# A change to a kernel

A Trainium2 kernel in raw Bass. Each change is traced through the code before it is run; then its result is given, and at the end why.

## The inputs

The reference program's inputs, by name, type and shape:

~~~text
L0_attn_x: float32 [4, 1024, 256]
L0_attn_miu_x: float32 [1, 1, 256]
L0_attn_lam: float32 [5, 1, 1, 256]
L0_attn_A: float32 [256, 160]
L0_attn_Bp: float32 [5, 32, 256]
L0_attn_td_miu: float32 [1, 1, 256]
L0_attn_tdA: float32 [256, 64]
L0_attn_tdB: float32 [64, 256]
L0_attn_u: float32 [4, 64]
L0_attn_Wk: float32 [256, 256]
L0_attn_Wv: float32 [256, 256]
L0_attn_Wr: float32 [256, 256]
L0_attn_Wo: float32 [256, 256]
L0_attn_Wg1: float32 [256, 160]
L0_attn_Wg2: float32 [160, 256]
L0_attn_gamma: float32 [256]
L0_attn_beta: float32 [256]
L0_ffn_Wr: float32 [256, 8]
L0_ffn_br: float32 [8]
L0_ffn_W1: float32 [8, 256, 512]
L0_ffn_b1: float32 [8, 512]
L0_ffn_W2: float32 [8, 512, 256]
L0_ffn_b2: float32 [8, 256]
~~~

## The kernel

This version passes the check below. Parts that the changes do not touch are left out, as marked.

~~~python
from contextlib import ExitStack
import numpy as np
import concourse.bass as bass
from concourse import mybir
F32 = mybir.dt.float32
F32R = mybir.dt.float32r
I32 = mybir.dt.int32
U32 = mybir.dt.uint32
ALU = mybir.AluOpType
ACT = mybir.ActivationFunctionType
AX = mybir.AxisListType
P = 128
# ... lines 13 to 76 left out
def program(nc, io):
    with ExitStack() as ctx:
# ... lines 79 to 96 left out
        S = sb("S", [P, 2, UB * CC, P])
# ... lines 98 to 105 left out
        expert = sb("expert", [1, FT], I32)
# ... lines 107 to 111 left out
        R, K = (RK[:, 2 * COLS * k:2 * COLS * (k + 1)].rearrange("p (u c b n) -> p u c b n", u=2, c=CC, b=UB) for k in range(2))
# ... lines 113 to 146 left out
        s = {n: ctx.enter_context(nc.semaphore("s_" + n)) for n in (
            "cv cn c1 c2 w x0 x1 x2 x3 x4 x5 x6 x7 xk ck0 ck1 ck2 z_pool omx bn ag ve rs nm xna xnd xnp tr tc sc ws lg xx hm h hi lo "
            "four hg hf hc cx ls lgc lgt bst cst wvc ew1 ew2 "
            "step exp cnt cnb bw slot att ohp inv back srow drow ex "
# ... lines 151 to 183 left out
        before = w1s[:, 1, 1, :]
# ... lines 185 to 260 left out
        def tensor_program(pe):
            def ln_transpose(j):
# ... lines 263 to 267 left out
                elif j > 1:
# ... lines 269 to 287 left out
            def first_codes():
                pe.wait_ge(s["xx"], 1)
                pe.wait_ge(s["four"], 1)
                for g in range(NS):
                    if g == 2:
                        pe.wait_ge(s["tc"], NJ - 1)
                    elif g == 4:
# ... lines 295 to 342 left out
            def table(g):
                pe.wait_ge(s["att"], 3)
                pe.wait_ge(s["h"], NCH)
                pe.wait_ge(s["ohp"], g + 1)
                for t in range(8 * g, 8 * g + 8):
                    i1 = pe.matmul(FA[:, 0:2 * FT], at_row[:, t, :], at_tile[:, t, :], start=(t == 0), stop=(t == NT - 1))
                i1.then_inc(s["inv"])
            def mixed(u, c, n):
                q = seq(u, c)
                if n == 0:
                    if u:
                        pe.wait_ge(s["cr1"], CRN * (c + 1))
                    elif c:
# ... lines 356 to 363 left out
                elif n == 1:
                    if q:
                        pe.wait_ge(s["tg"], q)
                elif n == 2:
                    pe.wait_ge(s["m"], nth(u, c, 1))
                elif n == 3:
# ... lines 370 to 530 left out
                i1.then_inc(s["sm"])
            def gate_up(u, c):
                q = seq(u, c)
                pe.wait_ge(s["tg"], q + 1)
                pe.wait_ge(s[f"gr{u}"], GRN * (c + 1))
                if not q:
                    pe.wait_ge(s["gx"], 2)
                if c < NCH - 1:
                    pe.wait_ge(s["S_new"], q + 1)
                else:
                    pe.wait_ge(s["o"], q)
                for b in range(UB):
                    pe.matmul(BB[:, b * C:(b + 1) * C], tg[:, u, b * P:(b + 1) * P], wg2[:, :], start=(b == 0), stop=False)
                for b in range(UB):
                    i1 = pe.matmul(BB[:, b * C:(b + 1) * C], tgx[:, u, b * P:(b + 1) * P], wg2x[:, :], start=False, stop=(b == UB - 1))
                i1.then_inc(s["gg"])
            def gated_back(u, c):
                pe.wait_ge(s["z"], seq(u, c) + 1)
                for b in range(UB):
                    for cc in range(CC):
                        i1 = pe.transpose(Y[:, b * C + cc * P:b * C + (cc + 1) * P], z[:, b, cc * P:(cc + 1) * P], ident)
                i1.then_inc(s["zt"])
            def output(u, c):
                pe.wait_ge(s["zc"], seq(u, c) + 1)
                for b in range(UB):
                    for cc in range(CC):
                        i1 = pe.matmul(BB[:, b * C:(b + 1) * C], zT[:, b, cc * P:(cc + 1) * P], wo[:, cc, :], start=(cc == 0), stop=(cc == 1))
                i1.then_inc(s["om"])
            number = {}
            def tokens(f):
                pe.wait_ge(s[f"xs{f % 2}"], 16 * (f // 2 + 1))
                if f == 0:
                    pe.wait_ge(s["ex"], 1)
                    pe.wait_ge(s["back"], 1)
                else:
                    pe.wait_ge(s["fh"], f)
                for cc in range(CC):
                    i1 = pe.transpose(FA[:, cc * P:(cc + 1) * P], xs[:, f % 2, cc * P:(cc + 1) * P], ident)
                i1.then_inc(s["fxt"])
                number[f] = pe.value_load(expert[0:1, f:f + 1], min_val=0, max_val=E - 1)
            def hidden(f):
                pe.wait_ge(s["fx"], f + 1)
                if f:
                    pe.wait_ge(s["fy"], f)
                pe.wait_ge(s["fw"], f + 1)
                for k in range(HC):
                    for cc in range(CC):
                        i1 = pe.matmul(FB[:, k * P:(k + 1) * P], w1s[:, cc, k, :], xsT[:, cc, :], start=(cc == 0), stop=(cc == 1))
                i1.then_inc(s["fhm"])
            def down(f):
                pe.wait_ge(s["fh"], f + 1)
                if f == 0:
                    pe.wait_ge(s["ew2"], 128)
                for k in range(HC):
                    i1 = pe.matmul(FB[:, 0:C], hsT[:, k, :], w2[:, bass.ds(number[f] * (HC * C) + k * C, C)], start=(k == 0), stop=(k == HC - 1))
                i1.then_inc(s["fym"])
            def half(h):
                u, c = h % 2, h // 2
                fa, fb, fc = tiles_of(h)
                v = other(u, c)
                mixed(u, c + 1, 0)
# ... lines 592 to 597 stand in the diff
                    tokens(fa)
                    mixed(u, c + 1, 1)
                    key_back(u, c)
                    hidden(fa)
                    decay_down(u, c + 1)
                    state(u, c)
                mixed(u, c + 1, 2)
                read_out(u, c, 0)
                read_out(u, c, 1)
                decay_up(u, c + 1)
                if short(h):
                    state(u, c)
                first_levels(*v)
                if fa is not None:
                    down(fa)
                key(u, c + 1)
                if fb is not None:
                    tokens(fb)
                mixed(u, c + 1, 3)
                gate_up(u, c)
                value(u, c + 1)
                if fb is not None:
                    hidden(fb)
                middle_levels(*v)
                mixed(u, c + 1, 4)
                if fb is not None:
                    down(fb)
                if fc is not None:
                    tokens(fc)
                receptance(u, c + 1)
                if fc is not None:
                    hidden(fc)
                last_levels(*v)
                gated_back(u, c)
                gate_down(u, c + 1)
                if not short(h + 1):
                    output(u, c)
                if fc is not None:
                    down(fc)
            for j in range(NJ):
                ln_transpose(j)
                if j:
                    ln_logits(j - 1)
            first_codes()
            ln_logits(NJ - 1)
            codes(0)
            mixed(0, 0, 0)
            mixed(0, 0, 1)
            logits_back()
            pe.wait_ge(s["w"], 208)
            decay_down(0, 0)
            mixed(0, 0, 2)
            codes_of_tokens(0)
            decay_up(0, 0)
            codes_of_tokens(1)
            key(0, 0)
            mixed(0, 0, 3)
            codes_of_tokens(2, 3, 4)
            pe.wait_ge(s["wvc"], 1)
            value(0, 0)
            totals_back()
            mixed(0, 0, 4)
            receptance(0, 0)
            counts()
            mixed(1, 0, 0)
            codes(2)
            gate_down(0, 0)
            pe.wait_ge(s["ls"], 1)
            pe.wait_ge(s["step"], 6)
            first_levels(0, 0)
            mixed(1, 0, 1)
            codes(3)
            decay_down(1, 0)
            mixed(1, 0, 2)
            decay_up(1, 0)
            middle_levels(0, 0)
            key(1, 0)
            codes(4)
            mixed(1, 0, 3)
            value(1, 0)
            last_levels(0, 0)
            mixed(1, 0, 4)
            receptance(1, 0)
            codes(5)
            gate_down(1, 0)
            mixed(0, 1, 0)
            first_levels(1, 0)
            mixed(0, 1, 1)
            key_back(0, 0)
            codes(6)
            decay_down(0, 1)
            state(0, 0)
            mixed(0, 1, 2)
            read_out(0, 0, 0)
            read_out(0, 0, 1)
            codes(7)
            decay_up(0, 1)
            table(0)
            key(0, 1)
            mixed(0, 1, 3)
            table(1)
            middle_levels(1, 0)
            gate_up(0, 0)
            value(0, 1)
# ... lines 702 to 708 stand in the diff
            for h in range(1, NU - 2):
                half(h)
            c = NCH - 1
            first_levels(1, c)
            tokens(LAST[0])
            read_out(0, c, 0)
            read_out(0, c, 1)
            hidden(LAST[0])
            gate_up(0, c)
            middle_levels(1, c)
            down(LAST[0])
            tokens(LAST[1])
            hidden(LAST[1])
            last_levels(1, c)
            gated_back(0, c)
            down(LAST[1])
            tokens(LAST[2])
            read_out(1, c, 0)
            read_out(1, c, 1)
            output(0, c)
            hidden(LAST[2])
            gate_up(1, c)
            down(LAST[2])
            gated_back(1, c)
            output(1, c)
        def vector_program(dve):
            def moments(j):
                st, mv, rs, nm = moments_of(j)
                dve.wait_ge(s[f"x{j}"], 16)
                for t in range(4):
                    i1 = dve.bn_stats(st[:, t, :], xall[:, 4 * j + t, :])
                i1.then_inc(s["bn"])
                dve.wait_ge(s["bn"], j + 1)
                if j > 1:
                    dve.wait_ge(s["xna"], j - 1)
                    dve.wait_ge(s["xnp"], j - 1)
                for t in range(4):
                    i1 = dve.bn_aggr(mv[:, t, :], st[:, t, :])
                i1.then_inc(s["ag"])
                dve.wait_ge(s["ag"], j + 1)
                dve.tensor_scalar(rs, mv[:, :, 1], EPS_LN, None, ALU.add).then_inc(s["ve"])
            def normalise(j):
                st, mv, rs, nm = moments_of(j)
                dve.wait_ge(s["rs"], j + 1)
                dve.scalar_tensor_tensor(nm, mv[:, :, 0], -1.0, rs, ALU.mult, ALU.mult).then_inc(s["nm"])
                dve.tensor_scalar(xtok[:, 4 * j + 2, :], xall[:, 4 * j + 2, :], mv[:, 2, 0:1], rs[:, 2:3], ALU.subtract, ALU.mult).then_inc(s["xnd"])
            def shifted(c):
                for cc in range(CC):
                    dve.wait_ge(s["sc"], CC * (2 + STRIPS.index(c)) + cc + 1)
                    i1 = dve.scalar_tensor_tensor(codes_in(c, cc), tokens_of(c, cc, 0), cvec(MX, cc), codes_in(c, cc), ALU.mult, ALU.add)
                i1.then_inc(s["xx"])
            def shifted_half(u):
                for cc in range(CC):
                    dve.wait_ge(s["sc"], CC * u + cc + 1)
                    for b in range(UB):
                        own = half_of(codes_in(0, cc), u)[:, :, b, :]
                        i1 = dve.scalar_tensor_tensor(own, half_of(tokens_of(0, cc, 0), u)[:, :, b, :], cvec(MX, cc), own, ALU.mult, ALU.add)
                i1.then_inc(s["xx"])
            def first_low():
                for k, (b, at, step, s0, n) in enumerate(first_strips()):
                    dve.wait_ge(s["hc"], k + 1)
# ... lines 770 to 803 left out
            ex, oh, pre = (area(n) for n in range(3))
# ... lines 805 to 811 left out
            def less_maximum():
                dve.wait_ge(s["ls"], 1)
                step(1, dve.tensor_reduce(m1, Lg, AX.X, ALU.max))
                dve.tensor_tensor(ex, Lg, bcast(m1, E), ALU.subtract).then_inc(s["step"])
            def probabilities():
                dve.wait_ge(s["exp"], 1)
                step(3, dve.tensor_reduce(m1, ex, AX.X, ALU.add))
                dve.reciprocal(m1, m1).then_inc(s["step"])
            def largest():
                dve.wait_ge(s["step"], 4)
                dve.tensor_tensor(ex, ex, bcast(m1, E), ALU.mult).then_inc(s["ve"])
                dve.wait_ge(s["ve"], NJ + 1)
                dve.tensor_reduce(prob[:, :], ex, AX.X, ALU.max).then_inc(s["ve"])
                dve.wait_ge(s["ve"], NJ + 2)
                dve.tensor_tensor(oh, ex, bcast(prob[:, :], E), ALU.is_equal).then_inc(s["ve"])
# ... lines 827 to 864 left out
            def at_rows(g):
                iota = rout[:, IOTA:IOTA + P].rearrange("p (o n) -> p o n", o=1).broadcast_to([P, 8, P])
                dve.tensor_tensor(at_row[:, 8 * g:8 * g + 8, :], iota, bcast(placef[:, 1, 8 * g:8 * g + 8], P), ALU.is_equal).then_inc(s["ohp"])
            def table():
                dve.wait_ge(s["inv"], 4)
                dve.tensor_copy(of_row[:, :, :], FA[:, 0:2 * FT].rearrange("p (x f) -> p f x", x=2)).then_inc(s["back"])
            def rows_of_tiles():
                dve.wait_ge(s["back"], 1)
                dve.tensor_copy(src_row[:, :], of_row[:, :, 0]).then_inc(s["srow"])
                dve.scalar_tensor_tensor(spare[:, :], of_row[:, :, 0], 0.0, con[:, SPARE:SPARE + 1].broadcast_to([P, FT]), ALU.is_equal, ALU.mult).then_inc(s["drow"])
                dve.wait_ge(s["drow"], 1)
                dve.scalar_tensor_tensor(dst_row[:, :], of_row[:, :, 0], -1.0, spare[:, :], ALU.add, ALU.add).then_inc(s["drow"])
            def experts_of_tiles():
                tno = rout[0:1, TILE_NO:TILE_NO + FT * (E - 1)].rearrange("p (j e) -> p j e", e=E - 1)
                w2c = flat(res[0:1, 1, :, :])[:, 0:FT * (E - 1)].rearrange("p (j e) -> p j e", e=E - 1)
                ef = small[0:1, 0:FT]
                dve.wait_ge(s["slot"], 1)
                step(15, dve.tensor_tensor(w2c, tno, en[0:1, 0:E - 1].rearrange("p (o e) -> p o e", o=1).broadcast_to([1, FT, E - 1]), ALU.is_ge))
                step(16, dve.tensor_reduce(ef, w2c, AX.X, ALU.add))
                dve.tensor_copy(expert[:, :], ef).then_inc(s["ex"])
            def mixed(u, c, n):
# ... lines 886 to 891 left out
                elif n == 1:
                    if q:
                        dve.wait_ge(s["gm"], q)
                elif n == 2:
                    if q:
                        dve.wait_ge(s["vm"], q)
                elif n == 3:
# ... lines 899 to 918 left out
            def level(u, c, li):
# ... lines 920 to 925 left out
                elif q:
# ... lines 927 to 960 left out
                dve.tensor_tensor(k2, k2, bcast(tt[:, :, 1], B), ALU.mult)
                dve.tensor_tensor(totals(u, 2 * B), tt[:, :, 0], tt[:, :, 1], ALU.mult).then_inc(s["gr"])
            def levels(u, c, *of):
                for li in of:
                    level(u, c, li)
            def decay_state(u, c):
                q = seq(u, c)
                dve.wait_ge(s["y"], q + 1)
                dve.wait_ge(s["gr"], NGROW * (q + 1))
                tot_ = D[:, u, CHUNK_TOT:CHUNK_TOT + CC * UB]
                for h in range(H2):
                    rows = slice(HEAD * h, HEAD * (h + 1))
                    Sh = S[rows, u, :, HEAD * h:HEAD * (h + 1)].rearrange("p (b c) i -> p c b i", b=UB)
                    for cc in range(CC):
                        i1 = dve.tensor_tensor(Sh[:, cc], Sh[:, cc], bcast(tot_[rows, cc * UB:(cc + 1) * UB], HEAD), ALU.mult)
                i1.then_inc(s["S_dec"])
            def add_state(u, c):
                q = seq(u, c)
                dve.wait_ge(s["sm"], q + 1)
                dve.wait_ge(s["S_dec"], q + 1)
                for h in range(H2):
                    rows = slice(HEAD * h, HEAD * (h + 1))
                    Sh = S[rows, u, :, HEAD * h:HEAD * (h + 1)]
                    i1 = dve.tensor_tensor(Sh, Sh, heads(BB[rows, 0:UB * CC * HEAD]), ALU.add)
                i1.then_inc(s["S_new"])
            def variance(u, c):
                q = seq(u, c)
                dve.wait_ge(s["sq"], q + 1)
                dve.tensor_reduce(gv, heads(squared(u, c)), AX.X, ALU.add).then_inc(s["va"])
                dve.wait_ge(s["va"], q + 1)
                dve.tensor_scalar(gv, gv, 1.0 / HEAD, EPS_GN, ALU.mult, ALU.add).then_inc(s["gv"])
            def normed(u, c):
                q = seq(u, c)
                dve.wait_ge(s["gy"], q + 1)
                if c < NCH - 1:
                    dve.wait_ge(s["sm"], q + 1)
                dve.tensor_tensor(heads(flat(yn)), heads(Y[:, :]), bcast(gy, HEAD), ALU.mult).then_inc(s["yg"])
            def affine(u, c):
                q = seq(u, c)
                dve.wait_ge(s["yg"], q + 1)
                dve.tensor_tensor(yn[:, :, :], yn[:, :, :], gab[:, 0:1, :].broadcast_to([P, UB, C]), ALU.mult).then_inc(s["ym"])
                dve.wait_ge(s["ym"], q + 1)
                dve.tensor_tensor(yn[:, :, :], yn[:, :, :], gab[:, 1:2, :].broadcast_to([P, UB, C]), ALU.add).then_inc(s["yb"])
            def gated(u, c):
                q = seq(u, c)
                dve.wait_ge(s["gg"], q + 1)
                dve.wait_ge(s["yb"], q + 1)
                dve.tensor_tensor(flat(z), flat(yn), BB[:, :], ALU.mult).then_inc(s["z"])
            def gate_terms(u, c):
                dve.wait_ge(s["th"], seq(u, c) + 1)
                dve.tensor_tensor(ghl[:, u, 1, :].bitcast(F32R), tg[:, u, UN:UN + QT], ghl[:, u, 0, :], ALU.subtract).then_inc(s["tx"])
            def expert_out(f):
                dve.wait_ge(s["fym"], f + 1)
                dve.wait_ge(s["bp"], f + 1)
                if f > 1:
                    dve.wait_ge(s[f"ys{f % 2}"], 16 * (f // 2))
                dve.scalar_tensor_tensor(ys[:, f % 2, :], FB[:, 0:C], of_row[:, f, 1:2], b2t[:, f % 2, :], ALU.mult, ALU.add).then_inc(s["fy"])
            def half(h):
                u, c = h % 2, h // 2
                fa, fb, fc = tiles_of(h)
                v = other(u, c)
# ... lines 1022 to 1029 stand in the diff
                add_state(u, c)
                grow(*v, 1)
                levels(*v, 0)
                if fa is not None:
                    expert_out(fa)
                grow(*v, 2)
                key(u, c + 1)
                levels(*v, 1)
                variance(u, c)
                mixed(u, c + 1, 3)
                grow(*v, 4)
                added(u, c + 1, 3)
                normed(u, c)
                affine(u, c)
                grow(*v, 8)
                mixed(u, c + 1, 4)
                grow(*v, 16)
                if fb is not None:
                    expert_out(fb)
                levels(*v, 2, 3, 4)
                grow(*v, 32)
                added(u, c + 1, 4)
                gated(u, c)
                grow(*v, 64)
                levels(*v, 5, 6)
                if fc is not None:
                    expert_out(fc)
            dve.wait_ge(s["z_pool"], 1)
            dve.wait_ge(s["cv"], 16)
            dve.tensor_scalar(omx, vec[:, MX:MX + CC], -1.0, 1.0, ALU.mult, ALU.add).then_inc(s["omx"])
            moments(0)
            moments(1)
            for j in range(NJ):
                normalise(j)
                if j + 2 < NJ:
                    moments(j + 2)
            weights()
            shifted_half(0)
            centred()
            shifted_half(1)
            first_low()
            mixed(0, 0, 0)
            added(0, 0, 0)
            mixed(0, 0, 1)
            added(0, 0, 1)
            mixed(0, 0, 2)
            low_codes(0)
            added(0, 0, 2)
            logits()
            less_maximum()
            key(0, 0)
            probabilities()
            mixed(0, 0, 3)
            largest()
            added(0, 0, 3)
            low_codes(1)
            shifted(2)
            mixed(0, 0, 4)
            added(0, 0, 4)
            mixed(1, 0, 0)
            added(1, 0, 0)
            tiles_of_experts()
            low_codes(2)
            shifted(3)
            grow(0, 0, 1)
            dve.wait_ge(s["z_pool"], 3)
            levels(0, 0, 0)
            levels(0, 0, 1)
            grow(0, 0, 2)
            mixed(1, 0, 1)
            added(1, 0, 1)
            mixed(1, 0, 2)
            grow(0, 0, 4)
            low_codes(3)
            shifted(4)
            grow(0, 0, 8)
            added(1, 0, 2)
            levels(0, 0, 2, 3)
            grow(0, 0, 16)
            key(1, 0)
            levels(0, 0, 4)
            grow(0, 0, 32)
            mixed(1, 0, 3)
            added(1, 0, 3)
            low_codes(4)
            shifted(5)
            mixed(1, 0, 4)
            added(1, 0, 4)
            places()
            gate_terms(0, 0)
            grow(0, 0, 64)
            levels(0, 0, 5, 6)
            slots()
            low_codes(5)
            mixed(0, 1, 0)
            shifted(6)
            added(0, 1, 0)
            gate_terms(1, 0)
            mixed(0, 1, 1)
            shifted(7)
            added(0, 1, 1)
            mixed(0, 1, 2)
            places_of_tiles()
            low_codes(6)
            at_rows(0)
            at_rows(1)
            grow(1, 0, 1)
            low_codes(7)
            levels(1, 0, 0)
            levels(1, 0, 1)
            grow(1, 0, 2)
            added(0, 1, 2)
            decay_state(0, 0)
            grow(1, 0, 4)
# ... lines 1144 to 1153 stand in the diff
            affine(0, 0)
            added(0, 1, 4)
            gated(0, 0)
            levels(1, 0, 2, 3)
# ... lines 1158 to 1166 stand in the diff
                half(h)
            c = NCH - 1
            gate_terms(1, c)
            grow(1, c, 1)
            levels(1, c, 0, 1)
            grow(1, c, 2)
            grow(1, c, 4)
            variance(0, c)
            grow(1, c, 8)
            normed(0, c)
            levels(1, c, 2, 3)
            expert_out(LAST[0])
            grow(1, c, 16)
            levels(1, c, 4)
            grow(1, c, 32)
            affine(0, c)
            gated(0, c)
            grow(1, c, 64)
            levels(1, c, 5, 6)
            expert_out(LAST[1])
            variance(1, c)
            normed(1, c)
            affine(1, c)
            gated(1, c)
            expert_out(LAST[2])
        def scalar_program(act):
            def normalise(j):
                st, mv, rs, nm = moments_of(j)
                act.wait_ge(s["nm"], j + 1)
                for t in range(2):
                    i1 = act.activation(xtok[:, 4 * j + t, :], xall[:, 4 * j + t, :], ACT.Identity, bias=nm[:, t:t + 1], scale=rs[:, t:t + 1])
                i1.then_inc(s["xna"])
            def columns(j):
                act.wait_ge(s["tr"], j + 1)
                for cc in range(CC):
                    i1 = act.activation(xrow(j, 1)[:, cc, :], pair_of(j)[cc][:, :], ACT.Copy)
                i1.then_inc(s["tc"])
            def scaled(c):
                if c > 1:
                    act.wait_ge(s["hm"], c - 1)
                else:
                    act.wait_ge(s["xnd"], NJ)
                    act.wait_ge(s["xnp"], NJ)
                for cc in range(CC):
                    act.activation(codes_in(c, cc), tokens_of(c, cc, 1), ACT.Copy, scale=omx[:, cc:cc + 1]).then_inc(s["sc"])
            def scaled_half(u):
                act.wait_ge(s["tc"], NJ - 1 + u)
                act.wait_ge(s["xna"], NJ - 1)
                act.wait_ge(s["xnd"], NJ - 1)
                act.wait_ge(s["xnp"], NJ - 1)
                for cc in range(CC):
                    act.activation(half_of(codes_in(0, cc), u), half_of(tokens_of(0, cc, 1), u), ACT.Copy, scale=omx[:, cc:cc + 1]).then_inc(s["sc"])
            def weights_of_tokens(n):
                k, cc = n % 2, n // 2
                act.wait_ge(s["xna"], 2)
                act.wait_ge(s["xnd"], 2)
                act.wait_ge(s["xnp"], 2)
                act.activation(wAs[:, k, cc, :], wA[:, cc, :], ACT.Copy, scale=omx[:, cc:cc + 1] if k else cvec(MX, cc)).then_inc(s["ws"])
            def four_copies():
                act.wait_ge(s["c1"], 48)
                act.activation(wA4.rearrange("p a (o n) -> p a o n", n=LORA),
                               wA.rearrange("p c (g o n) -> p (c g) o n", g=NS, o=1).broadcast_to([P, CC * NS, 4, LORA]), ACT.Copy).then_inc(s["four"])
# ... lines 1229 to 1256 left out
            def exponentials():
                ex = flat(res[:, 0, :, :])[:, 0:256]
                act.wait_ge(s["step"], 2)
                act.activation(ex, ex, ACT.Exp).then_inc(s["exp"])
# ... lines 1261 to 1342 left out
                act.activation(squared(u, c), Y[:, :], ACT.Square).then_inc(s["sq"])
            def gated_back(u, c):
                act.wait_ge(s["zt"], seq(u, c) + 1)
                act.activation(flat(zT), Y[:, :], ACT.Copy).then_inc(s["zc"])
            def out(u, c):
                q = seq(u, c)
                act.wait_ge(s["om"], q + 1)
                if c:
                    act.wait_ge(s[f"st{u}"], 16 * c)
                act.activation(flat(res[:, u, :, :]), BB[:, :], ACT.Copy).then_inc(s["o"])
            def last_bias(f):
                act.wait_ge(s[f"b2{f % 2}"], 16 * (f // 2 + 1))
                if f == 0:
                    act.wait_ge(s["back"], 1)
                act.activation(b2t[:, f % 2, :], b2t[:, f % 2, :], ACT.Copy, scale=of_row[:, f, 1:2]).then_inc(s["bp"])
            def first_bias():
                act.wait_ge(s["ex"], 1)
                e = act.value_load(expert[0:1, 0:1], min_val=0, max_val=E - 1)
                act.dma_start(b2t[:, 0, :], io["b2"][bass.ds(e * C, C)].partition_broadcast(P)).then_inc(s["b20"], 16)
            number = {}
            def tokens(f):
                act.wait_ge(s["fxt"], f + 1)
                if f:
                    act.wait_ge(s["fhm"], f)
                act.activation(xsT[:, :, :].rearrange("p c n -> p (c n)"), FA[:, 0:C], ACT.Copy).then_inc(s["fx"])
                number[f] = act.value_load(expert[0:1, f:f + 1], min_val=0, max_val=E - 1)
            def weights(f):
                if f:
                    act.wait_ge(s["fhm"], f)
                else:
                    act.wait_ge(s["ew1"], 144)
                    act.wait_ge(s["ex"], 1)
                n = act.value_load(expert[0:1, f:f + 1], min_val=0, max_val=E - 1)
                act.activation(w1s[:, :, :, :].rearrange("p c k n -> p (c k n)"), w1[:, bass.ds(n * (CC * HID), CC * HID)], ACT.Copy).then_inc(s["fw"])
            def rectified(f):
                act.wait_ge(s["fhm"], f + 1)
                if f:
                    act.wait_ge(s["fym"], f)
                for k in range(HC):
                    i1 = act.activation(hsT[:, k, :], FB[:, k * P:(k + 1) * P], ACT.Relu, bias=b1c[:, bass.ds(number[f] * HC + k, 1)])
                i1.then_inc(s["fh"])
            def half(h):
                u, c = h % 2, h // 2
                fa, fb, fc = tiles_of(h)
                v = other(u, c)
                if short(h):
                    spread(u, c)
                    out((h - 1) % 2, (h - 1) // 2)
                    decay_down(u, c + 1)
                    key_back(u, c)
                else:
                    tokens(fa)
                    spread(u, c)
                    last_bias(fa)
                    key_back(u, c)
                    rectified(fa)
                    decay_down(u, c + 1)
                bonus(*v)
                if fa is not None:
                    weights(fa + 1)
                squares(u, c)
# ... lines 1404 to 1409 stand in the diff
                    last_bias(fb)
                saved(*v, 4)
                value(u, c + 1)
                if fb is not None:
                    rectified(fb)
                    weights(fb + 1)
                saved(*v, 16)
                if fc is not None:
                    tokens(fc)
                saved(*v, 32)
                if fc is not None:
                    last_bias(fc)
                receptance(u, c + 1)
                if fc is not None:
                    rectified(fc)
                gated_back(u, c)
                block(*v)
                if h == NU - 3:
                    bonus(u, c + 1)
                gate_down(u, c + 1)
                if h == NU - 3:
                    spread(*v)
                if fc is not None:
                    weights(fc + 1)
                if not short(h + 1):
                    out(u, c)
            act.dma_start(vec[:, :], io["vec"]).then_inc(s["cv"], 16)
            act.dma_start(con[:, :], io["con"]).then_inc(s["cn"], 16)
            for dst, src in ((wrt, io["Wr"].rearrange("(c p) n -> p c n", p=P)),
                             (wA, io["A"].rearrange("(c p) n -> p c n", p=P)), (brr[:, :], io["br"].partition_broadcast(P))):
                act.dma_start(dst, src).then_inc(s["c1"], 16)
            act.wait_ge(s["z_pool"], 1)
            act.activation(small[:, 60:61], mhalf, ACT.Identity)
            act.wait_ge(s["omx"], 1)
            for j in range(NJ):
                normalise(j)
                if j:
                    columns(j - 1)
                else:
                    four_copies()
                if 3 <= j < 3 + 2 * CC:
                    weights_of_tokens(j - 3)
            scaled_half(0)
            columns(NJ - 1)
            scaled_half(1)
            first_codes()
            logits_kept()
            codes(0)
            act.wait_ge(s["w"], 208)
            decay_down(0, 0)
            decay(0, 0)
            exponentials()
            codes(1)
            scaled(2)
            value(0, 0)
            totals_kept()
            receptance(0, 0)
            counted()
            bonus(0, 0)
            codes(2)
            scaled(3)
            gate_down(0, 0)
            saved(0, 0, 2)
            saved(0, 0, 4)
            codes(3)
            decay_down(1, 0)
            scaled(4)
            decay(1, 0)
            saved(0, 0, 16)
            saved(0, 0, 32)
            codes(4)
            scaled(5)
            value(1, 0)
            act.wait_ge(s["z_pool"], 4)
            block(0, 0)
            receptance(1, 0)
            bonus(1, 0)
            codes(5)
            scaled(6)
            gate_down(1, 0)
            spread(0, 0)
            key_back(0, 0)
            scaled(7)
            codes(6)
            decay_down(0, 1)
            squares(0, 0)
            codes(7)
            decay(0, 1)
            saved(1, 0, 2)
            saved(1, 0, 4)
            saved(1, 0, 16)
            value(0, 1)
            receptance(0, 1)
            gated_back(0, 0)
            saved(1, 0, 32)
# ... lines 1505 to 1511 stand in the diff
            tokens(LAST[0])
            last_bias(LAST[0])
            saved(1, c, 2)
            saved(1, c, 4)
            squares(0, c)
            rectified(LAST[0])
            weights(LAST[1])
            saved(1, c, 16)
            tokens(LAST[1])
            last_bias(LAST[1])
            saved(1, c, 32)
            rectified(LAST[1])
            block(1, c)
            gated_back(0, c)
            spread(1, c)
            weights(LAST[2])
            tokens(LAST[2])
            last_bias(LAST[2])
            squares(1, c)
            out(0, c)
            rectified(LAST[2])
            gated_back(1, c)
            out(1, c)
        def gpsimd_program(pool):
            def inverse_deviation(j):
                rs = moments_of(j)[2]
                pool.wait_ge(s["ve"], j + 1)
                pool.tensor_tensor(rs, rs, mhalf[:, 0:1].broadcast_to([P, 4]), ALU.pow).then_inc(s["rs"])
            def normalise(j):
                st, mv, rs, nm = moments_of(j)
                pool.wait_ge(s["rs"], j + 1)
                pool.tensor_scalar(xtok[:, 4 * j + 3, :], xall[:, 4 * j + 3, :], mv[:, 3, 0:1], rs[:, 3:4], ALU.subtract, ALU.mult).then_inc(s["xnp"])
            def difference(u, c):
                q = seq(u, c)
                if q:
                    pool.wait_ge(s["m"], 5 * q)
                else:
                    pool.wait_ge(s["tc"], 3)
                if q == 1:
                    pool.wait_ge(s["tc"], NJ - 1)
                elif c == NCH // 2:
                    pool.wait_ge(s["tc"], NJ)
                pool.tensor_tensor(ba[:, :, :, :], xunit(u, c, 0), xunit(u, c, 1), ALU.subtract).then_inc(s["ba"])
            def deviation(u, c):
                pool.wait_ge(s["gv"], seq(u, c) + 1)
                pool.tensor_tensor(gy, gv, mhalf[:, 0:1].broadcast_to([P, UB * GROUPS]), ALU.pow).then_inc(s["gy"])
            def tokens(f):
                if f == 0:
                    pool.wait_ge(s["srow"], 1)
                    pool.wait_ge(s["xk"], 16 * (NJ + 1))
                if f > 1:
                    pool.wait_ge(s["fxt"], f - 1)
                pool.indirect_dma_start(xs[:, f % 2, :], None, xn_d, bass.IndirectOffsetOnAxis(src_row[:, f:f + 1], 0)).then_inc(s[f"xs{f % 2}"], 16)
            landed = [("out", 16 * (NCH + 1))]
            def after_last_sum(name, count):
                pool.wait_ge(s[landed[-1][0]], landed[-1][1])
                landed.append((name, count))
            def expert_rows(f):
                if f == 0:
                    pool.wait_ge(s["drow"], 2)
                pool.wait_ge(s["fy"], f + 1)
# ... lines 1573 to 1606 left out
            pool.memset(AP_[:, :, :, :, :], 0.0).then_inc(s["z_pool"])
            pool.memset(aT, 0.0).then_inc(s["z_pool"])
            for j in range(NJ):
                inverse_deviation(j)
                normalise(j)
            pool.memset(aT1, 0.0).then_inc(s["z_pool"])
            difference(0, 0)
            difference(1, 0)
            difference(0, 1)
            deviation(0, 0)
            difference(1, 1)
            tokens(0)
            tokens(1)
            for h in range(1, NU - 2):
                half(h)
            c = NCH - 1
            attention_rows(1, c - 1)
            deviation(0, c)
            tokens(LAST[2])
            expert_rows(LAST[0])
            expert_rows(LAST[1])
            deviation(1, c)
            attention_rows(0, c)
            expert_rows(LAST[2])
            attention_rows(1, c)
        def sync_program(sp):
            def load(j):
                sp.dma_start(xall[:, 4 * j:4 * j + 4, :], xdr[j, :, :, :]).then_inc(s[f"x{j}"], 16)
            def keep_codes(c):
                sp.wait_ge(s["hi"], c + 1)
                sp.wait_ge(s["lo"], c + 1)
                for t in range(NB):
                    sp.dma_start(kept(c, t), codes_hl[c % 3][LORA * t:LORA * (t + 1), :, :, :].rearrange("p x i n -> p x (i n)")).then_inc(s[f"ck{c % 3}"], 16)
            def codes(u, c):
                q = seq(u, c)
                if c:
                    sp.wait_ge(s["mm"], nth(u, c - 1, 4))
                src = cd_d[2 * LORA * c:2 * LORA * (c + 1), :].rearrange("r (s b n) -> r s b n", s=NS, b=NB)
                for k in range(2):
                    sp.dma_start(cd[2 * LORA * k:2 * LORA * (k + 1), u, :, :].rearrange("r s (b n) -> r s b n", b=UB),
                                 src[:, :, UB * u:UB * (u + 1), :]).then_inc(s[f"cr{u}"], 16)
            def keep_gate(u, c):
                sp.wait_ge(s["th"], seq(u, c) + 1)
                sp.wait_ge(s["tx"], seq(u, c) + 1)
                if c:
                    sp.wait_ge(s[f"gr{u}"], GRN * c)
                own = gd_d[2 * LORA * u:2 * LORA * (u + 1), :]
                for t in range(4):
                    sp.dma_start(own[:, QT * t:QT * (t + 1)].rearrange("(x r) n -> r x n", x=2), ghl[LORA * t:LORA * (t + 1), u, :, :]).then_inc(s[f"gd{u}"], 16)
            def gate(u, c):
                sp.wait_ge(s[f"gd{u}"], GDN * (c + 1))
                if c:
                    sp.wait_ge(s["gg"], seq(u, c) - 1)
                for k in range(2):
                    sp.dma_start(tgx[2 * LORA * k:2 * LORA * (k + 1), u, :].bitcast(F32), gd_d[2 * LORA * u:2 * LORA * (u + 1), :]).then_inc(s[f"gr{u}"], 16)
            def out_is_x(k):
                if k < NCH:
                    at = slice(NB * P * k, NB * P * (k + 1))
                    sp.dma_start(io["out"][at, :], io["x"][at, :]).then_inc(s["out"], 16)
                else:
                    sp.dma_start(io["out"][TOK:TOK + P, :], io["x"][0:P, :]).then_inc(s["out"], 16)
            def bias(f):
                if f > 1:
                    sp.wait_ge(s["fy"], f - 1)
                e = sp.value_load(expert[0:1, f:f + 1], min_val=0, max_val=E - 1)
                sp.dma_start(b2t[:, f % 2, :], io["b2"][bass.ds(e * C, C)].partition_broadcast(P)).then_inc(s[f"b2{f % 2}"], 16)
            def half(h):
                u, c = h % 2, h // 2
                if c + 1 + u < NCH:
                    codes(1 - u, c + 1 + u)
                keep_gate(*other(u, c))
                for f in tiles_of(h):
                    if f is not None:
                        bias(f + 1)
                gate(*other(u, c))
            for j in range(NJ):
                load(j)
            sp.dma_start(w1s[:, 1, 1:3, :], io["before"].rearrange("p (k n) -> p k n", k=2)).then_inc(s["bw"], 16)
            for q in range(4):
                sp.dma_start(braw[LORA * q:LORA * (q + 1), :, :], io["Bp"].rearrange("s r c -> r s c")).then_inc(s["c2"], 16)
            sp.dma_start(rout, io["rout"]).then_inc(s["c2"], 16)
            for dst, src in (
                    (tdA[:, :, :], io["tdA"].rearrange("(c p) n -> p c n", p=P)), *((tdB[TDR * b:TDR * (b + 1), :], io["tdB"]) for b in range(UB)),
                    (wk[:, :, :], io["WkT"].rearrange("(c p) n -> p c n", p=P)),
                    (wv[:, :, :], io["WvT"].rearrange("(c p) n -> p c n", p=P)),
                    (wr[:, :, :], io["WrT"].rearrange("(c p) n -> p c n", p=P)),
                    (wg1[:, :, :], io["Wg1"].rearrange("(c p) n -> p c n", p=P)),
                    (wo[:, :, :], io["WoT"].rearrange("(c p) n -> p c n", p=P)),
                    (wg2[:, :], io["Wg2"][0:P, :]), (sq[:, 0, :], io["Wg2"][P:2 * P, :]),
                    (gab[:, 0, :], io["gamma"].partition_broadcast(P)), (gab[:, 1, :], io["beta"].partition_broadcast(P)),
                    (msk[:, :, :], io["msk"])):
                sp.dma_start(dst, src).then_inc(s["w"], 16)
            sp.wait_ge(s["z_pool"], 2)
            sp.dma_start(xn_d[0:1, :], hsT[0:1, 0:CC, :]).then_inc(s["xk"], 16)
            for j in range(NJ):
                sp.wait_ge(s["xna"], j + 1)
                sp.wait_ge(s["xnd"], j + 1)
                sp.wait_ge(s["xnp"], j + 1)
                sp.dma_start(xkr[j, :, :, :], xtok[:, 4 * j:4 * j + 4, :]).then_inc(s["xk"], 16)
            keep_codes(0)
            for k in range(2):
                out_is_x(k)
            sp.wait_ge(s["ck0"], CSN)
            codes(1, 0)
            for k in range(2, 4):
                out_is_x(k)
            keep_codes(1)
            out_is_x(4)
            sp.wait_ge(s["ck1"], CSN)
            codes(0, 1)
            for c in range(2, NCH - 1):
                keep_codes(c)
                if c + 3 <= NCH:
                    out_is_x(c + 3)
                if c == 5:
                    keep_gate(0, 0)
                elif c == 6:
                    gate(0, 0)
                    keep_gate(1, 0)
            keep_codes(NCH - 1)
            gate(1, 0)
            codes(1, 1)
            for k in range(3):
                sp.wait_ge(s[f"ck{k}"], CSN * ((NCH + 2 - k) // 3))
            sp.dma_start(b1c[:, :], io["b1c"]).then_inc(s["ew1"], 16)
            for e in range(E):
                sp.dma_start(w1[:, e * CC * HID:(e + 1) * CC * HID].rearrange("p (c n) -> p c n", c=CC),
                             io["W1"][e].rearrange("(c p) n -> p c n", p=P)).then_inc(s["ew1"], 16)
            for e in (7, 0, 1, 2, 3, 4, 5, 6):
                if e < 4:
                    sp.wait_ge(s["inv"], e + 1)
                sp.dma_start(w2[:, e * HC * C:(e + 1) * HC * C].rearrange("p (c n) -> p c n", c=HC),
# ... lines 1739 to 1745 left out
            sp.wait_ge(s["out"], 16 * (NCH + 1))
            sp.wait_ge(s["st0"], 16 * NCH)
            sp.wait_ge(s["st1"], 16 * NCH)
            for u in range(2):
                sp.wait_ge(s[f"ys{u}"], 16 * ((FT + 1 - u) // 2))
# ... lines 1751 to 1774 left out
    before = np.zeros((P, 2 * P), np.float32)
# ... lines 1776 to 1782 left out
    con, rout, msk, before = constants()
# ... lines 1784 to 1802 left out
~~~

## The check

Each version is built for the chip and then run in the instruction-level simulator with its race detector on. The run must end, and the outputs must be finite and agree with the reference within bounds. A version can fail by a data race, a semaphore race, a deadlock, NaN or inf, wrong values, a read of memory that it has not written, or a refusal by the build. The simulator fills memory that was never written with NaN and refuses most reads of bytes that still belong to an earlier tile. The race detector takes semaphore waits and drains, with what follows from them, as order. Queue order serves between TensorE's matmuls and transposes, except in the row-tile case below; on another engine it does not order a compute instruction's write after an earlier compute instruction's read, whatever the distance. It also counts as data races, when nothing orders them, two engines on one PSUM bank and 32-partition quadrant, reads included; two matmuls from different row tiles of one tiling mode into one bank and quadrant; and two Pool instructions in which different Q7 cores both read or both write the same 16 partitions, the cores being counted from each operand's start partition. A wait on an engine's compute instruction covers its earlier compute instructions. Most reads of SBUF or PSUM bytes last written under another tensor's name are refused, padding included.

## Change 1, to the kernel above

~~~diff
--- before.py
+++ after.py
@@ -592,6 +592,8 @@
                 if short(h):
                     output((h - 1) % 2, (h - 1) // 2)
                     mixed(u, c + 1, 1)
+                    if h == 1:
+                        table(3)
                     decay_down(u, c + 1)
                     key_back(u, c)
                 else:
@@ -702,7 +704,6 @@
             mixed(0, 1, 4)
             table(2)
             receptance(0, 1)
-            table(3)
             gated_back(0, 0)
             gate_down(0, 1)
             last_levels(1, 0)
@@ -1022,8 +1023,14 @@
                 mixed(u, c + 1, 0)
                 added(u, c + 1, 0)
                 gate_terms(*v)
+                if h == 1:
+                    at_rows(3)
                 mixed(u, c + 1, 1)
                 added(u, c + 1, 1)
+                if h == 1:
+                    experts_of_tiles()
+                    table()
+                    rows_of_tiles()
                 mixed(u, c + 1, 2)
                 added(u, c + 1, 2)
                 decay_state(u, c)
@@ -1144,10 +1151,9 @@
             add_state(0, 0)
             key(0, 1)
             variance(0, 0)
+            at_rows(2)
             grow(1, 0, 8)
             mixed(0, 1, 3)
-            at_rows(2)
-            at_rows(3)
             added(0, 1, 3)
             normed(0, 0)
             mixed(0, 1, 4)
@@ -1158,9 +1164,6 @@
             grow(1, 0, 16)
             levels(1, 0, 4)
             grow(1, 0, 32)
-            experts_of_tiles()
-            table()
-            rows_of_tiles()
             grow(1, 0, 64)
             levels(1, 0, 5, 6)
             for h in range(1, NU - 2):
@@ -1404,6 +1407,7 @@
                 decay(u, c + 1)
                 saved(*v, 2)
                 if h == 1:
+                    first_bias()
                     weights(0)
                 if fb is not None:
                     tokens(fb)
@@ -1505,7 +1509,6 @@
             gate_down(0, 1)
             act.wait_ge(s["z_pool"], 5)
             block(1, 0)
-            first_bias()
             for h in range(1, NU - 2):
                 half(h)
             c = NCH - 1
~~~

### Trace

**Step 1, hunks.**
- Tensor `half`: `table(3)` at h == 1, after `mixed(1, 1, 1)` and before `decay_down(1, 1)`. It touches bank FA, `at_row`, `at_tile`, `ohp` and `inv`.
- Tensor prologue: the old `table(3)` goes, between `receptance(0, 1)` and `gated_back(0, 0)`.
- Vector `half`: at h == 1, `at_rows(3)` comes after `gate_terms(0, 1)`. Then `experts_of_tiles`, `table` and `rows_of_tiles` come after `added(1, 1, 1)`. They touch `at_row`, `res[0:1, 1]`, `small`, `expert`, `of_row`, `src_row`, `dst_row`, `step`, `ex`, `back`, `srow` and `drow`.
- Vector prologue: `at_rows(2)` moves ahead of `grow(1, 0, 8)`, and `at_rows(3)` leaves.
- Vector prologue: the three routing calls leave.
- Scalar `half`: `first_bias()` is placed before `weights(0)`. It touches `b2t[:, 0]` and `b20`.
- Scalar prologue: the old `first_bias()` goes.

**Step 2, is `table(3)` executed exactly once?** It sits under `if short(h)`. `short` is not printed. The else branch calls `tokens(fa)`. In `half(1)` the scalar engine does `weights(0)` only after its first branch, and `rectified(fa)` would need `fw` through `hidden(fa)`. With fa set, the passing code would therefore have blocked on the tensor and scalar queues: `hidden(0)` waits `fw` 1, and scalar `rectified(0)` stands before `weights(0)`. The passing kernel thus has short(1) true, and `table(3)` runs once. `inv` reaches 4.

**Step 3, do the four table pieces wait on the right rows?** `table(2)` waits `ohp` >= 3. `at_rows(0)`, `(1)` and `(2)` remain in that order in the prologue, giving 3. `table(3)` waits 4, given by `at_rows(3)`. Trips are t = 0..7, 8..15, 16..23 and 24..31, with start at t = 0 and stop at t = NT - 1. Each group reads only its own rows, so moving them keeps the values.

**Step 4, cycle between tensor and vector?** Before `at_rows(3)` the vector queue has `mixed(1, 1, 0)`, `added(1, 1, 0)` and `gate_terms(0, 1)`. The last waits `th` >= 3, from the gate of (0, 1). Both tensor and scalar `gate_down(0, 1)` stand before their `half(1)`. Tensor `mixed(1, 1, 0)` waits `cr1` >= 2·CRN, from `codes(1, 1)` on sync, which precedes the weight loads. `output(0, 0)` waits `zc` >= 1, from the scalar prologue. Tensor `mixed(1, 1, 1)` waits `tg` >= 3, again the three gates already computed. So the tensor engine reaches `table(3)` needing only `at_rows(3)`.

Vector `mixed(1, 1, 1)` waits `gm` >= 3, and tensor `mixed(1, 1, 1)` stands ahead of `table(3)`. Then vector `table()` waits `inv` >= 4, which needs nothing later from vector. Had `table(3)` stood behind tensor `mixed(1, 1, 2)`, its `m` wait would have to be traced too. It stands in front. No cycle here.

**Step 5, the sync queue.** It waits `inv` 1 to 4 before w2 loads 0 to 3, ahead of its `half(1)`. It is now held longer. Does anything ahead of `table(3)` need sync's `half(1)`? That half issues `codes(0, 2)`, used in `half(2)`, and the gate of (0, 1), used by `gate_up(0, 1)`. `gate_up(1, 0)` needs `gr1` from `gate(1, 0)`, issued before the loads. The b1c and w1 loads (`ew1` 144) also precede the `inv` waits. Sync is not in a cycle on the printed lines; lines 1739 to 1745 are left out.

**Step 6, the Pool queue.** `tokens(0)` waits `srow` >= 1 ahead of Pool's `half(1)`. Vector reaches `rows_of_tiles` after `mixed(1, 1, 1)`. The `ba` it needs comes from `difference(1, 1)`, which stands before `tokens(0)` and waits `m` >= 15, met by the fifteenth mix, `mixed(0, 1, 4)`. `deviation(0, 0)` also precedes. `deviation(1, 0)` is wanted only by `normed(1, 0)`, after the routing calls. Pool gets free in time.

**Step 7, the scalar queue.** `first_bias` waits `ex` >= 1, and only `weights(0)` and later work follows it. Ahead of it, `squares(1, 0)` and `decay(1, 1)` use tensor and vector results. Vector's path to `ex` waits on tensor `mixed(1, 1, 1)`, not on scalar work after `first_bias`. Its `b20` increment meets `last_bias(0)` at 16. The next `b20` increment, `bias(2)`, waits `fy` >= 1, which follows `bp` 1, so no other increment can satisfy that wait.

**Step 8, does anything clear FA between `table(2)` and `table(3)`?** The Trainium skill's PSUM page says that a `first_mm` matmul clears the bits of the whole bank on its quadrants, so the next unflagged matmul overwrites. The interval now holds `gated_back(0, 0)` into Y, `output(0, 0)` into BB, `receptance(0, 1)`, `gate_down`, `last_levels(1, 0)` and `mixed(1, 1, 0..1)`. The first two are printed and are not FA. The bodies of the others are left out, though `mixed(0, 1, 3..4)` and `middle_levels(1, 0)` already stood between table pieces. A later FA writer, `tokens(0)`, waits `back` >= 1, so the read of `table()` is safe.

**Step 9, scratch bytes.** `w2c` is `res[0:1, 1]`. Scalar `out(0, 0)` in `half(1)` writes `res[:, 0]`, a different half. `out(1, 0)` waits `om`, which follows `gated_back(1, 0)`, `z` and vector `gated(1, 0)`, queued after `experts_of_tiles`. A wait on that instruction covers the earlier ones, so this pair is ordered.

Does `out(0, 0)` hit `placef`, read by `at_rows(3)`? Formerly `output(0, 0)` followed `table(3)` and so `at_rows(3)`; that order is now lost. The place of `placef` is in left-out lines. Likewise `squares(1, 0)`, `spread` and `bonus` formerly followed the scalar `ex` wait and now need not. The storage of `squared(u, c)`, `rout`, `en` and `small` is not printed, so this stays a risk without a shown overlap.

**Step 10, `at_row` and weights.** The e = 3 load of w2 waits `inv` >= 4, which follows `at_rows(3)` and its matmuls; loads 4 to 6 follow in the queue. The earlier pieces keep their guards. `at_rows(2)` moves forward past `grow(1, 0, 8)` and `mixed(0, 1, 3)`; no printed line writes those rows at that time.

**Step 11, the readers of the new results.** Tensor `tokens(0)` waits `ex`, `back` and `xs0`; scalar `weights(0)` waits `ex`; `last_bias(0)` waits `back`; Pool `expert_rows(0)` waits `drow` 2. `bias(1)` on sync has no `ex` wait of its own; its guard, if any, is in the left-out lines before sync's halves. `first_bias` precedes `last_bias(fb)`, so `b20` is issued in time. Operands are unchanged in kind, so there is no new legality question.

**Step 12, weighing.** No deadlock follows from the queues, and the counts end at the same values. The riskiest new access is the scratch write of `experts_of_tiles` into `res[0:1, 1]` inside `half(1)`, closed by `pe.wait_ge(s["z"], seq(u, c) + 1)` in `gated_back` ahead of the output. The remaining doubt is a hidden alias behind the lost orders of step 9, a data race if present. The forecast is a pass.

Verdict before the run: it passes the check (chance of passing: 69 in 100).

### Result

The version failed with a data race.

~~~text
RaceCondition: Single-core race (core 0)
READ(expert) without proper synchronization with prior op WRITE(expert) which is DVE instruction #286, but this READ is only synchronized with DVE instructions through #280.
Prior Instruction I-7037 : DVE TensorCopy wait:S[s_step]>=16 out=[dt.int32@expert_set:[[39, 1], [1, 39]]] in=[dt.float32@small_set:[[96, 1], [1, 39]]]  update:S[s_ex]++1
Current Instruction I-12982 :  SP TensorLoad out=[R[SP_tmp_load_expert_12981]] in=[dt.int32@expert_set+1:[[39, 1], [1, 1]]] 
~~~

## Trying a fix

The SP TensorLoad of element 1 of `expert` is the `value_load` in `bias(1)`; the unordered write is DVE #286, the `tensor_copy` that increments `ex`. SP is ordered only through #280. In sync `half(1)`, `keep_gate(0, 1)` waits `tx` >= 3, supplied by `gate_terms(0, 1)`. Formerly `experts_of_tiles()` stood in the vector prologue, ahead of that instruction, so `tx` covered the copy. The change moved it behind `gate_terms(*v)`; `inv` >= 4 reaches only `at_rows(3)`, also ahead of the copy. The first bias load on SP therefore needs `ex` >= 1. Waiting in `bias` keeps the vector move. Later biases wait `fy`, which follows the copy; `first_bias`, scalar `weights(0)` and tensor `tokens(0)` already wait `ex`.

~~~diff
--- before.py
+++ after.py
@@ -1672,4 +1672,6 @@
                 if f > 1:
                     sp.wait_ge(s["fy"], f - 1)
+                else:
+                    sp.wait_ge(s["ex"], 1)
                 e = sp.value_load(expert[0:1, f:f + 1], min_val=0, max_val=E - 1)
                 sp.dma_start(b2t[:, f % 2, :], io["b2"][bass.ds(e * C, C)].partition_broadcast(P)).then_inc(s[f"b2{f % 2}"], 16)
~~~

`ex` is incremented once, by the copy itself, so the wait orders the load after it and changes no count. SP now holds `bias(1)` until the copy; `gate(0, 1)` behind it serves `gate_up(0, 1)` in `half(2)`, and `codes(0, 2)` is issued earlier, so no cycle shows. The remaining risk is a hidden race on scratch, such as `res[0:1, 1]` against `squares(1, 0)`, whose storage is not printed. A pass is the likelier result. Chance of passing: 75 in 100.

The patched version passed the check.

The run confirms that one `ex` wait in `bias` closes the reported race, and the check found no second race or deadlock behind it; the patched version was not run on a chip. The bodies of `other` and `seq` are left out; that sync's `half(1)` calls `keep_gate(0, 1)` with `tx` >= 3 is read from how the printed lines use them. The patch cures the fault. Sync's queue now holds at `bias(1)` until the copy; no part of the change is given up. Putting `experts_of_tiles()` alone ahead of `gate_terms(*v)` would also restore the order for this read, but would take back part of the move; it was not run. `table()` could not go with it while `at_rows(3)` stays behind `gate_terms(*v)`, since its wait for `inv` >= 4 needs those rows.

## Why change 1 failed

A wait on an engine's compute instruction covers that instruction and the engine's earlier compute instructions, never a later one; the check states the first half. Before the change, `tx` protected this read because the copy stood ahead of `gate_terms(0, 1)` on the vector queue.

A chip can meet the same fault. The Trainium skill's architecture page says engines are independent and unsynchronized access to the same memory is a real hazard. A number read before the copy has written it can fetch the wrong `b2` row. Not run; whether sync wins depends on timing.

The trace in hindsight. Step 11 reached the place and dropped it: "`bias(1)` on sync has no `ex` wait of its own; its guard, if any, is in the left-out lines". It left the guard open without asking which printed wait had been doing that work. The answer was on printed lines: `keep_gate(*other(u, c))` comes before `bias(f + 1)` in sync's `half`, and the diff reverses the two vector calls behind it.

Step 5 tested the sync queue for a cycle only, never for what its waits still covered. Step 12 then ranked the `res[0:1, 1]` scratch write as the riskiest access and left `bias(1)` out; its claim that the remaining doubt was a hidden alias was false.

The aliases feared in step 9 were never shown, and the patched version, which keeps the moved blocks, passes without a report of them. The semaphore counts in steps 4, 6 and 7 stand.

To carry over. When a producer moves later on its queue, list every reader on other engines and find the wait that covered each. A reader with no wait of its own may have relied on a semaphore from an instruction that the producer has now passed.
